# A change to a kernel

A Trainium2 kernel in raw Bass. Each change is traced through the code before it is run; then its result is given, and at the end why.

## The inputs

From the reference program:

~~~python
kernel_name = 'mk_flamingo_gated_d1_seqx_r4_6d0349'
~~~

The reference program's inputs, by name, type and shape:

~~~text
x: float32 [4, 512, 256]
ctx_1024: float32 [4, 1024, 256]
g_xattn: float32 [1]
g_ffn: float32 [1]
L0_xattn_Wq: float32 [256, 256]
L0_xattn_bq: float32 [256]
L0_xattn_Wk: float32 [256, 256]
L0_xattn_bk: float32 [256]
L0_xattn_Wv: float32 [256, 256]
L0_xattn_bv: float32 [256]
L0_xattn_Wo: float32 [256, 256]
L0_xattn_bo: float32 [256]
L0_ffn_gate_w: float32 [256, 8]
L0_ffn_gate_b: float32 [8]
L0_ffn_sw1: float32 [1, 256, 512]
L0_ffn_sb1: float32 [1, 512]
L0_ffn_sw2: float32 [1, 256, 256]
L0_ffn_sb2: float32 [1, 256]
L0_ffn_rw1: float32 [8, 256, 512]
L0_ffn_rb1: float32 [8, 512]
L0_ffn_rw2: float32 [8, 256, 256]
L0_ffn_rb2: float32 [8, 256]
~~~

## The kernel

This version passes the check below. Parts that the changes do not touch are left out, as marked.

~~~python
import math
from contextlib import ExitStack
import concourse.bass as bass
from concourse import mybir
F32 = mybir.dt.float32
F32R = mybir.dt.float32r
BF16 = mybir.dt.bfloat16
I32 = mybir.dt.int32
U32 = mybir.dt.uint32
ALU = mybir.AluOpType
ACT = mybir.ActivationFunctionType
X_AXIS = mybir.AxisListType.X
P = 128
NB, NQ, NK, D = 4, 512, 1024, 256
NH, DH = 16, 16
# ... lines 16 to 18 left out
HG = 4
NG = NH // HG
UNITS = NB * NG
TERMS = ((0, 0), (0, 1), (1, 0), (1, 1), (0, 2), (2, 0))
SROWS = len(TERMS) * DH
MROWS = SROWS + 3
# ... lines 25 to 32 left out
ROW = 272
# ... lines 34 to 45 left out
def build(nc, x, ctx_in, gates, wqkv, bqkv, wo, bo, gate_w, gate_b, wexp, b1, b2, ident, tri, out):
# ... lines 47 to 56 left out
    with ExitStack() as es:
        sb = lambda name, shape, dt=F32, st=es: st.enter_context(nc.sbuf_tensor(name, shape, dt))
        ps = lambda name, shape, st=es: st.enter_context(nc.psum_tensor(name, shape, F32))
        sem = lambda name: es.enter_context(nc.semaphore(name))
# ... lines 61 to 71 left out
        b2_p = sb("b2_p", [NE, 3, D], BF16, sP)
        sP.close()
        sb("early_weights", [P, EARLY, WU, UNIT], F32R)
        strip = nc.alloc_sbuf_tensor_at("strip", [MROWS - SROWS, HG, NQ], BF16, offset=W0 + 8192)
# ... lines 76 to 101 left out
        z_names = [("a_in", [P, QT, D], F32), ("zT0", [P, 2, DT, BLK], F32R), ("wo_s", [P, DT, D], F32),
                   ("aT", [P, DT, BLK], F32), ("zT1", [P, 2, DT, BLK], F32R), ("zT2", [P, 2, DT, BLK], F32R),
                   ("zx012", [P, 3, QT, ROW], F32),
# ... lines 105 to 118 left out
        a_in, zT0, wo_s, aT, zT1, zT2, zx012, pt, small, cmp, rank, chosen, before, held, uone, slf, slot_f, slot_u, nt2, tok, spare = (
# ... lines 120 to 126 left out
        b_names = [("pr", [P, 4, HG, NQ], F32), ("vt", [P, NG, KT, HG * VW], F32), ("osb", [P, NQ], F32),
# ... lines 128 to 134 left out
        msb = sb("msb", [HG * QT, 2, 3, P], BF16, sB)
# ... lines 136 to 138 left out
        zx3 = sb("zx3", [P, QT, ROW])
# ... lines 140 to 158 left out
        kq_at = W0 + (LU + (LATE - NG) * WU) * 4 * UNIT
        assert kq_at >= B_END
        kq = nc.alloc_sbuf_tensor_at("kq", [MROWS, NG, HG * (NK + NQ)], BF16, offset=kq_at)
        kst = kq[:, :, 0:HG * NK].rearrange("r u (h t) -> r u h t", h=HG)
        qst = kq[:, :, HG * NK:].rearrange("r u (h t) -> r u h t", h=HG)
# ... lines 164 to 183 left out
        c_in = sem("c_in"); v_ld = [sem(f"unit_v_in{s}") for s in range(NG)]
# ... lines 185 to 195 left out
        unit_ld = [sem(f"unit_in{s}") for s in range(NG)]
        m_ld = [sem(f"max_in{s}") for s in range(NG)]
        m_full = sem("m_full"); m_free = sem("m_free")
        mt_full = sem("mt_full"); mt_copied = sem("mt_copied"); mt_split = sem("mt_split"); m_chain = sem("m_chain"); none_ok = sem("none_ok")
# ... lines 200 to 204 left out
        pool_c = sem("pool_chain"); w_ok = sem("w_ok")
        b1_st = sem("b1_rows_stored"); last_ld = sem("last_rows_in"); b1_ld = sem("b1_rows_in"); less_ok = sem("less_last_row"); ones_z = sem("ones_beside_rows")
        a_ld = sem("a_in"); at_full = sem("at_full"); at_ok = sem("at_ok")
        tail_c = sem("tail_in"); bo_in = sem("bo_in"); b_in = sem("bias_in"); bt_full = sem("bias_turned"); bt_ok = sem("bias_turn_copied"); bp_ok = sem("bias_parts"); bp_c = sem("bias_chain"); io_c = sem("index_chain"); bp_st = sem("bias_stored")
        xb_ok = sem("x_biased"); u_ok = sem("prefix_ok")
        wo_full = sem("wo_full"); wo_taken = sem("wo_taken"); zn_ok = sem("zn_ok"); zt_full = sem("zt_full")
# ... lines 211 to 237 left out
        def zx(b):
            return zx012[:, b] if b < 3 else zx3
# ... lines 240 to 246 left out
            return nc.values_load_multi_w_load_instructions(
                tab[0:1, at:at + n], engines=(engine,), min_val=16, max_val=16 * TAB)[1]
        T_W, T_E, T_ROW, T_WAIT = NR, NR + TAB, NR + 2 * TAB, NR + 3 * TAB
        TILES = HG * QT
        FIRST = 12
        REST = TILES - FIRST
        AHEAD = TILES + FIRST
        MAX_TURN = 2
        MAX_COPY = 3
        LEAD = 2
        EARLY_PLACES = [(NB - 2, 1, place) for place in ("v1", "v3", "f0", "f1")]
        EARLY_PLACES += [(NB - 2, 2, place) for place in ("f0", "f1")]
        EARLY_PLACES += [(NB - 1, c, place) for c in range(2) for place in ("v1", "v2", "v3", "f0", "f1")]
        def early_tiles(b, c, place):
            if not isinstance(b, int):
                return []
            return [i for i, where in enumerate(EARLY_PLACES) if where == (b, c, place)]
        TAIL = KT * (UNITS - 2) + 2 + LEAD
        ROUTER_AT = KT * (NG - 2) + 3
        def score_bank(s, j):
            if isinstance(s, int) and s >= TAIL and j >= 2:
                return psM[:, 1, (j - 2) * NQ:(j - 1) * NQ]
            return psS[:, j % 2]
        def router_stage(u, k, last):
            stage = KT * u + k - ROUTER_AT
            return stage if last and stage >= 0 else None
        def max_tiles(u, step):
            for j in (2 * step, 2 * step + 1):
                yield (j, 1, FIRST + j) if j < REST else (j, 2, j - REST)
        def bias_of(c, m):
            return bq_s[:, 0 if c == 2 else 1, m:m + 1]
        def exists(last, u):
            return not last or u < NG
        block = es.enter_context(nc.Block())
        @block.sync
        def _(sp):
            sp.dma_start(ctxt[:, 0], ctx_in[0, :, 0:BLK].rearrange("(k p) t -> p k t", p=P)).then_inc(ctx_ld[0], 16)
            sp.dma_start(idn[:], ident).then_inc(idn_in, 16)
            sp.dma_start(wA_raw[:, 1:3], wqkv[:, 1:3]).then_inc(wkv_in, 16)
            sp.dma_start(ctxt[:, 1], ctx_in[0, :, BLK:2 * BLK].rearrange("(k p) t -> p k t", p=P)).then_inc(ctx_ld[1], 16)
            sp.dma_start(wA_raw[:, 0], wqkv[:, 0]).then_inc(wq_in, 16)
            sp.dma_start(xs[:, 0:QT, :], x[0].rearrange("(t p) d -> p t d", p=P)).then_inc(x0_in, 16)
            sp.dma_start(tg_in[:], gates).then_inc(consts, 16)
            sp.dma_start(bq_s[:], bqkv).then_inc(consts, 16)
            sp.dma_start(gw_raw[:], gate_w).then_inc(consts, 16)
            sp.dma_start(gb_s[:], gate_b).then_inc(consts, 16)
            sp.dma_start(trimask[:], tri).then_inc(consts, 16)
            sp.dma_start(b1_s[:], b1).then_inc(b_in, 16)
            sp.dma_start(b2_r[:], b2).then_inc(b_in, 16)
            for b in range(1, NB):
                sp.dma_start(xs[:, b * QT:(b + 1) * QT, :],
                             x[b].rearrange("(t p) d -> p t d", p=P)).then_inc(x_in, 16)
            def stores(b, load_next, beside=None):
                if load_next:
                    for h in range(2):
                        sp.wait_ge(t_split, 6 * b + 2 * h + 2)
                        sp.dma_start(ctxt[:, h], ctx_in[b + 1, :, h * BLK:(h + 1) * BLK].rearrange(
                            "(k p) t -> p k t", p=P)).then_inc(ctx_ld[h], 16)
                for c in range(3):
                    if c == 1 and beside:
                        beside()
                    if c < 2:
                        for s in range(2):
                            slot = 2 * c + s
                            sp.wait_ge(v_taken, 2 + 4 * b + slot + 1)
                            sp.dma_start(v_pad[b, 2 * slot:2 * slot + 2].rearrange("t p c -> p t c"),
                                         vst[:, slot].rearrange("p t h v -> p t (h v)")).then_inc(v_st[slot], 16)
                    for m in range(DT):
                        sp.wait_ge(k_ok, 2 + 6 * b + 2 * c + m + 1)
                        dst = q_parts[b] if c == 2 else k_parts[b, :, :, c * BLK:(c + 1) * BLK]
                        sp.dma_start(dst[:, m * P:(m + 1) * P, :].rearrange("s p t -> p s t"),
                                     parts[:, c, m]).then_inc(qk_st[c], 16)
            def load_unit(b, u):
                for t, (qp, kp) in enumerate(TERMS):
                    rows = slice(t * DH, (t + 1) * DH)
                    heads = slice(u * HG * DH, (u + 1) * HG * DH)
                    sp.dma_start(qst[rows, u], q_parts[b, qp, heads, :].rearrange("(h d) t -> d h t", d=DH)
                                 ).then_inc(unit_ld[u], 16)
                    sp.dma_start(kst[rows, u], k_parts[b, kp, heads, :].rearrange("(h d) t -> d h t", d=DH)
                                 ).then_inc(unit_ld[u], 16)
# ... lines 327 to 335 stand in the diff
                load_unit(0, 0)
            sp.wait_ge(strip_ok, 1)
            for u in range(NG):
                for half in range(2):
                    sp.dma_start(kst[SROWS:MROWS, u, :, half * BLK:(half + 1) * BLK], strip[:]).then_inc(ones_k, 16)
            stores(0, True)
            stores(1, True, first_unit)
# ... lines 343 to 353 stand in the diff
            load_values(0, 0)
            load_values(0, 1)
            load_unit(0, 2)
            load_values(0, 2)
            load_unit(0, 3)
            load_values(0, 3)
            for c in range(3):
                sp.wait_ge(qk_st[c], 32 + 32 * NB)
            for s in range(4):
                sp.wait_ge(v_st[s], 16 + 16 * NB)
            def late_weights(e, nth):
                if nth:
                    sp.wait_ge(wl_ld, 16 * nth)
# ... lines 367 to 375 stand in the diff
                    load_values(b + 1, u)
                if last:
                    return
                sp.wait_ge(o_taken, 4 * b + u + 2)
                sp.dma_start(attn[b, :, :, u * HG * DH:(u + 1) * HG * DH], ast[:, u % 2]).then_inc(a_st[u % 2], 16)
            sp.wait_ge(bt_ok, 1)
            sp.dma_start(b1_rows.rearrange("e (m p) -> (e m) p", p=P), b1_t[:]).then_inc(b1_st, 16)
            sp.wait_ge(bp_ok, 1)
            for s in range(3):
                sp.dma_start(b2_parts[s].rearrange("(e d) -> e d", d=D), b2_p[:, s]).then_inc(bp_st, 16)
            with sp.Fori(0, NB - 1) as b:
                for u in range(NG):
                    unit_dmas(b, u, False)
            for s in range(2):
                sp.wait_ge(a_st[s], 16 + 16 * (UNITS - NG) // 2)
            sp.dma_start(a_in[:], attn[0]).then_inc(a_ld, 16)
            def load_output(b):
                sp.wait_ge(at_full, b)
                sp.dma_start(a_in[:], attn[b]).then_inc(a_ld, 16)
            sp.wait_ge(wp_st, 32 * LATE)
            for u in range(NG):
                if u == 2:
                    load_output(1)
                unit_dmas(NB - 1, u, True)
                if u:
                    sp.wait_ge(s_full, HG * KT * (UNITS - NG + u))
                    late_weights(LATE - NG + u - 1, u - 1)
                if u == 2:
                    load_output(2)
            sp.wait_ge(s_full, HG * KT * UNITS)
            late_weights(LATE - 1, NG - 1)
            sp.wait_ge(pv_done, 4 + KT * UNITS)
            sp.wait_ge(bp_st, 16 * 3)
            sp.wait_ge(b2_ok, 1)
            sp.dma_start(b2_sh[0:3], b2_parts[:, NR * D:NE * D]).then_inc(b2_in, 16)
            late_weights(0, NG)
            sp.wait_ge(o_taken, UNITS + 1)
            sp.wait_ge(at_full, NB)
            for e in range(1, LATE - NG):
                late_weights(e, NG + e)
            sp.wait_ge(fill_ok, 2)
            spare_rows = zs[NR * REGION:SLOTS].rearrange("(k p) c -> p k c", p=P)
            sp.dma_start(spare_rows[:, :, 0:264], fill[:, 0:264].unsqueeze(1).to_broadcast([P, SPARES, 264])).then_inc(fill_st, 16)
            sp.dma_start(spare_rows[:, :, 264:272], spare_ids).then_inc(fill_st, 16)
            def store_base(b):
                sp.wait_ge(y_taken, b + 1)
                sp.dma_start(acc[b * NQ:(b + 1) * NQ].rearrange("(t p) d -> p t d", p=P),
                             xs[:, b * QT:(b + 1) * QT]).then_inc(base_st, 16)
            sp.wait_ge(tab_ok, 1)
            for e in range(0, NR, 4):
                for row in table(mybir.EngineType.SP, e, 4, SLOTS - P):
                    sp.dma_start(zs[bass.ds(row, P)], fill).then_inc(fill_st, 16)
            store_base(0)
            sp.wait_ge(brow_ok, 1)
            sp.dma_start(brow2[0:3], b2_parts.rearrange("s (e c) -> s e c", e=NE)).then_inc(brow_ld, 16)
            store_base(1)
            sp.wait_ge(sc_last, 16 * 2 * QT)
            sp.wait_ge(fill_st, 16 * (2 + NR))
            sp.wait_ge(tab_ok, 2)
            sp.wait_ge(added, 16)
            def load_tile(i):
                if i >= ZG:
                    sp.wait_ge(ry_ok, i - ZG + 1)
                    sp.wait_ge(id_ok, i - ZG + 1)
                row, = table(mybir.EngineType.SP, T_ROW + i, 1, SLOTS - P)
                sp.dma_start(zg[:, i % ZG], zs[bass.ds(row, P)]).then_inc(zg_ld[i % ZG], 16)
            for i in range(4):
                load_tile(i)
            store_base(2)
            store_base(3)
            for i in range(4, TILES_R):
                load_tile(i)
            sp.wait_ge(added, 16 * (TILES_R + 1))
            for b in range(NB):
                sp.dma_start(out[b].rearrange("(p r) d -> p (r d)", p=P),
                             acc[b * NQ:(b + 1) * NQ].rearrange("(p r) d -> p (r d)", p=P)).then_inc(out_st, 16)
            sp.wait_ge(out_st, 16 * NB)
        @block.gpsimd
        def _(pool):
            for s, n in ((f_full, 6), (f_taken, 2), (k_ok, 2), (v_taken, 2), (m_free, 2), (e_done, 2),
                         (pv_done, 4), (o_taken, 1)):
                pool.sem_inc(s, n)
            for c in range(3):
                pool.sem_inc(qk_st[c], 32)
            for s in range(4):
                pool.sem_inc(v_st[s], 16)
            for s in range(2):
                pool.sem_inc(a_st[s], 16)
            nc.gpsimd.memset(none[:], 0.0).then_inc(none_ok, 1)
            pool.wait_ge(none_ok, 1)
            nc.gpsimd.memset(vst[:, :, :, :, DH:VW].rearrange("p a b h v -> p (a b h) v"), 0.0).then_inc(pool_c, 1)
            pool.wait_ge(pool_c, 1)
            nc.gpsimd.memset(vst[:, :, :, :, DH:DH + 1].rearrange("p a b h v -> p (a b h) v"), 1.0).then_inc(pads, 1)
            pool.wait_ge(pads, 1)
            nc.gpsimd.memset(strip[:], 1.0).then_inc(strip_ok, 1)
            def split_max(n, parity):
                pool.wait_ge(mt_copied, n + 1)
                nc.gpsimd.tensor_tensor(msb[:, parity, 0], mcp[:], none[:].to_broadcast([HG * QT, P]), ALU.subtract).then_inc(m_chain, 1)
                pool.wait_ge(m_chain, 3 * n + 1)
                nc.gpsimd.tensor_tensor(mcp[:], mcp[:], msb[:, parity, 0], ALU.subtract).then_inc(m_chain, 1)
                pool.wait_ge(m_chain, 3 * n + 2)
                nc.gpsimd.tensor_tensor(msb[:, parity, 1], mcp[:], none[:].to_broadcast([HG * QT, P]), ALU.subtract).then_inc(m_chain, 1)
# ... lines 478 to 483 stand in the diff
                        pool.wait_ge(r_ok, 6 * b + 2 * c + m + 1)
                        nc.gpsimd.tensor_tensor(parts[:, c, m, 2], kf[:, m], parts[:, c, m, 1],
                                                ALU.subtract).then_inc(k_ok, 1)
            pool.wait_ge(z_ok, 1)
            nc.gpsimd.dma_start(wraw[:, 0], wexp[raw_of(NE - 1)]).then_inc(raw_ld[0], 16)
            nc.gpsimd.dma_start(wraw[:, 1], wexp[raw_of(NE - 2)]).then_inc(raw_ld[1], 16)
            with pool.Fori(0, NB) as b:
                third_parts(b)
            split_max(0, 0)
            pool.wait_ge(ones_k, 16 * 2 * NG)
            for c in range(3):
                pool.wait_ge(qk_st[c], 32 + 32 * NB)
            for s in range(4):
                pool.wait_ge(v_st[s], 16 + 16 * NB)
            pool.wait_ge(f_full, 6 + 6 * NB)
            pool.wait_ge(b_in, 32)
            nc.gpsimd.tensor_copy(b2_p[:, 0], b2_r[:]).then_inc(bp_c, 1)
            pool.wait_ge(bp_c, 1)
            nc.gpsimd.tensor_tensor(b2_r[:], b2_r[:], b2_p[:, 0], ALU.subtract).then_inc(bp_c, 1)
            pool.wait_ge(bp_c, 2)
            nc.gpsimd.tensor_copy(b2_p[:, 1], b2_r[:]).then_inc(bp_c, 1)
            pool.wait_ge(bp_c, 3)
            nc.gpsimd.tensor_tensor(b2_p[:, 2], b2_r[:], b2_p[:, 1], ALU.subtract).then_inc(bp_ok, 1)
            pool.wait_ge(bp_ok, 1)
            nc.gpsimd.iota(tok[:], pattern=[[P, NB * QT]], base=0, channel_multiplier=1).then_inc(io_c, 1)
            nc.gpsimd.iota(spare[:], pattern=[[P, 1 + SPARES]], base=NB * NQ, channel_multiplier=1).then_inc(io_c, 1)
            nc.gpsimd.iota(i_raw[:, 0:NR], pattern=[[REGION // P, NR]], base=0, channel_multiplier=0).then_inc(io_c, 1)
            nc.gpsimd.iota(i_raw[:, NR:NR + P], pattern=[[1, P]], base=0, channel_multiplier=-1).then_inc(io_c, 1)
            pool.wait_ge(io_c, 4)
            nc.gpsimd.tensor_copy(before[:, 0], i_raw[:, 0:NR]).then_inc(u_ok, 1)
            nc.gpsimd.memset(uone[:, 1], 1.0).then_inc(u_ok, 1)
            nc.gpsimd.tensor_scalar(uone[:, 0], i_raw[:, NR:NR + P], 0.0, None, ALU.is_gt).then_inc(u_ok, 1)
            def load_tail():
                nc.gpsimd.dma_start(wo_s[:], wo).then_inc(tail_c, 16)
                nc.gpsimd.dma_start(bo_s, bo).then_inc(bo_in, 16)
            def scale_bias():
                pool.wait_ge(bo_in, 16)
                pool.wait_ge(tanh_ok, 1)
                nc.gpsimd.tensor_tensor(bo_s, bo_s, tg[:, 0:1].to_broadcast([P, D]), ALU.mult).then_inc(u_ok, 1)
                pool.wait_ge(u_ok, 4)
            def bias_x(b):
                rows = xs[:, b * QT:(b + 1) * QT]
                nc.gpsimd.tensor_tensor(rows, rows, bo_s.unsqueeze(1).to_broadcast([P, QT, D]),
                                        ALU.add).then_inc(xb_ok, 1)
            def raw_at(e):
                return raw2[:] if e % 2 else wraw[:, 0]
            def last_row_at(nth):
                return aT[:, nth % 2]
            def last_row_in(nth, e):
                nc.gpsimd.dma_start(last_row_at(nth), wexp[raw_of(e), P - 1:P, 2 * FF:4 * FF].to_broadcast([P, 2 * FF])).then_inc(last_ld, 16)
            def less_last_row(nth, e, raw):
                if nth == 0:
                    pool.wait_ge(b1_st, 16)
                nc.gpsimd.dma_start(raw[P - 1:P, 2 * FF:4 * FF], b1_rows[raw_of(e):raw_of(e) + 1]).then_inc(b1_ld, 16)
                pool.wait_ge(last_ld, 16 * (nth + 1))
                nc.gpsimd.tensor_tensor(raw[:, 0:2 * FF], raw[:, 0:2 * FF], last_row_at(nth), ALU.subtract).then_inc(less_ok, 1)
                nc.gpsimd.tensor_tensor(raw[0:P - 1, 2 * FF:4 * FF], raw[0:P - 1, 2 * FF:4 * FF], last_row_at(nth)[0:P - 1],
                                        ALU.subtract).then_inc(less_ok, 1)
                pool.wait_ge(less_ok, 2 * nth + 2)
                pool.wait_ge(b1_ld, 16 * (nth + 1))
            def prepare(nth, e, r):
                hi, lo = (wall[:, w_at(e) + 12 * part:w_at(e) + 12 * (part + 1)].rearrange("p u c -> p (u c)")
                          for part in range(2))
                nc.gpsimd.tensor_copy(hi, wraw[:, r]).then_inc(pool_c, 1)
                pool.wait_ge(pool_c, 1 + nth + 1)
                nc.gpsimd.tensor_tensor(lo, wraw[:, r], hi.bitcast(F32), ALU.subtract).then_inc(w_ok, 1)
                pool.wait_ge(w_ok, nth + 1)
            def stage(e):
                raw, hi = raw_at(e), wraw[:, 1]
                pool.wait_ge(raw_ld[0], 16 * (2 + e))
                less_last_row(1 + e, e, raw)
                if e:
                    pool.wait_ge(wp_st, 32 * e)
                nc.gpsimd.tensor_copy(hi.bitcast(F32R), raw).then_inc(wp_hi, 1)
                pool.wait_ge(wp_hi, e + 1)
                nc.gpsimd.tensor_tensor(raw.bitcast(F32R), raw, hi, ALU.subtract).then_inc(wp_ok, 1)
                pool.wait_ge(wp_ok, e + 1)
                nc.gpsimd.dma_start(w_parts[e, :, 0:WCOLS], hi).then_inc(wp_st, 16)
                nc.gpsimd.dma_start(w_parts[e, :, WCOLS:2 * WCOLS], raw).then_inc(wp_st, 16)
                if e + 1 < LATE:
                    raw_in(e + 1)
            def raw_in(e):
                nc.gpsimd.dma_start(raw_at(e), wexp[raw_of(e)]).then_inc(raw_ld[0], 16)
                last_row_in(1 + e, e)
            for n in range(UNITS - 1):
                if n >= UNITS - NG:
                    bias_x(n - UNITS + NG)
                split_max(n + 1, (n + 1) % 2)
                if n == EARLY:
                    load_tail()
                elif n == 2 + LATE:
                    scale_bias()
                if n < EARLY:
                    pool.wait_ge(raw_ld[n], 16)
                    if n == 0:
                        last_row_in(0, NE - 2)
                    else:
                        less_last_row(0, NE - 2, wraw[:, 1])
                    prepare(n, NE - 1 - n, n)
                    if n == 1:
                        raw_in(0)
                elif n < 2 + LATE:
                    stage(n - 2)
# ... lines 587 to 594 stand in the diff
                            out=zs[:, :],
                            out_offset=bass.IndirectOffsetOnAxis(ap=slot_u[:, b, k * QT + t:k * QT + t + 1], axis=0),
# ... lines 597 to 602 stand in the diff
            nc.gpsimd.memset(fill, 0.0).then_inc(fill_c, 1)
            pool.wait_ge(fill_c, 1)
            nc.gpsimd.tensor_copy(fill[:, 264:272].bitcast(U32), spare[:, 0:1].to_broadcast([P, 8])).then_inc(fill_ok, 1)
            nc.gpsimd.tensor_copy(spare_ids.bitcast(U32), spare[:, 1:1 + SPARES].unsqueeze(2).to_broadcast([P, SPARES, 8])).then_inc(fill_ok, 1)
            pool.wait_ge(fill_ok, 2)
            nc.gpsimd.dma_start(acc[NB * NQ:].rearrange("(k p) d -> p k d", p=P),
                                fill[:, 0:D].unsqueeze(1).to_broadcast([P, 1 + SPARES, D])).then_inc(added, 16)
            nc.gpsimd.iota(row_i[:, 0:16], pattern=[[P, 16]], base=0, channel_multiplier=0).then_inc(io_c, 1)
            nc.gpsimd.iota(row_i[:, 16:16 + TAB], pattern=[[1, TAB]], base=0, channel_multiplier=0).then_inc(io_c, 1)
            nc.gpsimd.iota(row_i[:, 16 + TAB:64], pattern=[[REGION, NR]], base=0, channel_multiplier=0).then_inc(io_c, 1)
# ... lines 613 to 618 stand in the diff
            nc.gpsimd.memset(brow2[:].rearrange("p e c -> p (e c)").bitcast(F32), 0.0).then_inc(brow_ok, 1)
            pool.wait_ge(base_st, 16 * NB)
            pool.wait_ge(tab_ok, 3)
            for i in range(TILES_R):
                if i % 4 == 0:
                    waits = add_waits(mybir.EngineType.Pool, T_WAIT + i, 4)
                pool.wait_ge(ry_ok, i + 1)
                pool.wait_ge(id_ok, i + 1)
                pool.wait_ge(added, waits[i % 4])
                nc.gpsimd.indirect_dma_start(
                    out=acc[:, :], out_offset=bass.IndirectOffsetOnAxis(ap=ids[:, i:i + 1], axis=0),
                    in_=ysb[:, i % YB], in_offset=None, bounds_check=NB * NQ + (1 + SPARES) * P - 1, compute_op=ALU.add,
                    engine_sem=issued).then_inc(added, 16)
        @block.scalar
        def _(act):
            def sqrt_of(n):
                act.wait_ge(var_ok, n)
                nc.scalar.activation(std[:], veps[:], ACT.Sqrt).then_inc(std_ok, 1)
            def weights_high(part):
                nc.scalar.copy(wAH[:, part].rearrange("p a k c -> p (a k c)"),
                               wA_raw[:, part].rearrange("p a k c -> p (a k c)")).then_inc(wA_hi, 1)
            act.wait_ge(wkv_in, 16)
            weights_high(slice(1, 3))
            def high(b, c):
                act.wait_ge(f_full, 6 * b + 2 * c + 2)
                if c < 2:
                    act.wait_ge(ctx_ld[c], 16 * (b + 1))
                for k in range(DT):
                    if c == 2:
                        act.wait_ge(t_full, 2 * b + k + 1)
                    nc.scalar.copy(tH[:, c, k], psT[:, k] if c == 2 else ctxt[:, c, k]).then_inc(t_hi, 1)
            def biased(b, c):
                for m in range(DT):
                    act.wait_ge(f_full, 6 + 6 * b + 2 * c + m + 1)
                    act.wait_ge(qk_st[c], 32 * (b + 1))
                    nc.scalar.activation(parts[:, c, m, 0], psF[:, m], ACT.Identity,
                                         bias=bias_of(c, m)).then_inc(f_hi, 1)
            def second_parts(b, c):
                for m in range(DT):
                    act.wait_ge(f_taken, 2 + 6 * b + 2 * c + m + 1)
                    nc.scalar.copy(parts[:, c, m, 1], kf[:, m]).then_inc(r_ok, 1)
            def values(b, c):
                for s in range(2):
                    slot = 2 * c + s
                    act.wait_ge(v_full, 4 * b + slot + 1)
                    act.wait_ge(v_st[slot], 16 * (b + 1))
                    nc.scalar.copy(vst[:, slot, :, :, 0:DH], psV[:, s].rearrange("p t (h d) -> p t h d", d=DH)
                                   ).then_inc(v_taken, 1)
            def phase_a(b, last):
                values(b, 0)
                biased(b, 0)
                high(b, 2)
                second_parts(b, 0)
                values(b, 1)
                biased(b, 1)
                if not last:
                    high(b + 1, 0)
                    sqrt_of(b + 2)
                second_parts(b, 1)
                biased(b, 2)
                if not last:
                    high(b + 1, 1)
                second_parts(b, 2)
            def copy_max(n, parity):
                act.wait_ge(mt_full, n + 1)
                nc.scalar.copy(mcp[:], psO[0:TILES, parity, 0:P]).then_inc(mt_copied, 1)
            high(0, 0)
            high(0, 1)
            act.wait_ge(wq_in, 16)
            weights_high(slice(0, 1))
            sqrt_of(1)
            act.wait_ge(consts, 16 * 5)
            act.wait_ge(consts, 16 * 5)
            act.wait_ge(pads, 1)
            with act.Fori(0, NB - 1) as b:
                phase_a(b, False)
            phase_a(NB - 1, True)
            copy_max(0, 0)
            nc.scalar.activation(tg[:], tg_in[:], ACT.Tanh).then_inc(tanh_ok, 1)
            def exponentials(s, slot, j):
# ... lines 699 to 705 left out
            def unit_exps(b, u, last):
                n = 4 * b + u
                for k in range(KT):
                    ahead = exists(last, u + (k + LEAD) // KT)
                    for j in range(HG):
                        if ahead:
                            exponentials(8 * n + k + LEAD, (k + LEAD) % 4, j)
                        if k == MAX_COPY and j == 0 and exists(last, u + 1):
                            act.wait_ge(mt_split, n + 1)
# ... lines 715 to 725 left out
            def r_high(b):
                act.wait_ge(zt_full, b + 1)
# ... lines 728 to 741 left out
            with act.Fori(0, NB - 1) as b:
                for u in range(NG):
                    unit_exps(b, u, False)
            for u in range(NG):
# ... lines 746 to 814 left out
        def _(dve):
# ... lines 816 to 908 left out
            def reduce_tile(t, parity, i):
                dve.wait_ge(m_full, t + 1)
                V.tensor_reduce(mneg[:, parity, i:i + 1], psM[:, i % 2], X_AXIS, ALU.max,
# ... lines 912 to 916 left out
            def unit(b, u, last):
                n = 4 * b + u
                links = B1 + U_LINKS * n
                for k in range(KT):
                    for j, off, i in max_tiles(u, k):
                        if exists(last, u + off):
# ... lines 923 to 956 left out
            def r_scale(b):
# ... lines 958 to 964 left out
                for t in range(QT):
                    last = V.tensor_scalar(zx(b)[:, t, 0:D], xs[:, b * QT + t], mv[:, t, 0:1], rstd[:, t:t + 1],
# ... lines 967 to 978 left out
            def r_choose(b):
# ... lines 980 to 995 left out
                V.tensor_scalar(zx(b)[:, :, D:D + NR], pt[:, 3], tg[:, 1:2], None, ALU.mult)
                V.tensor_copy(zx(b)[:, :, D + NR:ROW].bitcast(U32),
# ... lines 998 to 1054 left out
            with dve.Fori(0, NB - 1) as b:
                for u in range(NG):
# ... lines 1057 to 1060 left out
            for u in range(NG):
# ... lines 1062 to 1128 left out
        def _(pe):
# ... lines 1130 to 1137 left out
            def turn_max(n, parity, tiles, first=False):
# ... lines 1139 to 1141 left out
                tr(psO[0:TILES, parity, 0:P], mneg[:, parity], idn[:]).then_inc(mt_full, 1)
            def early(b, c, place):
                for i in early_tiles(b, c, place):
# ... lines 1145 to 1150 left out
                    for half in range(2):
                        last = mm(psE[:, half * BLK:(half + 1) * BLK],
                                  qst[0:SROWS, 0, h, qt * P:(qt + 1) * P],
                                  kst[0:SROWS, 0, h, half * BLK:(half + 1) * BLK], start=True, stop=True)
# ... lines 1155 to 1194 left out
            def max_tile(t, slot, i):
                h, qt = divmod(i, QT)
                pe.wait_ge(m_free, t + 1)
                for half in range(2):
                    last = mm(psM[:, i % 2, half * BLK:(half + 1) * BLK],
                              qst[0:SROWS, slot, h, qt * P:(qt + 1) * P],
                              kst[0:SROWS, slot, h, half * BLK:(half + 1) * BLK], start=True, stop=True)
                last.then_inc(m_full, 1)
            def score_tile(s, slot, kt, j):
# ... lines 1204 to 1212 left out
                mm(score_bank(s, j), kst[:, slot, j, kt * P:(kt + 1) * P], qst[:, slot, j], start=True,
# ... lines 1214 to 1216 left out
            pe.wait_ge(ones_k, 16 * 2 * NG)
            pe.wait_ge(unit_ld[1], 16 * 12)
            BEFORE = 5
            for i in range(FIRST):
                max_tile(TILES + i, 1, i)
                if i == BEFORE:
                    pe.wait_ge(m_ld[0], 48)
# ... lines 1224 to 1237 left out
            def unit(b, u, last):
                n = 4 * b + u
                for k in range(KT):
                    nxt, kt = divmod(k + LEAD, KT)
                    slot = (u + nxt) % NG
                    ahead = exists(last, u + nxt)
                    tiles = [(j, off, i) for j, off, i in max_tiles(u, k) if exists(last, u + off)]
                    if ahead and kt == 0:
                        pe.wait_ge(m_ld[slot], 48 * (b + 1 + (u + 1) // NG))
# ... lines 1247 to 1254 left out
                    for j, off, i in tiles:
                        if off == 2 and i == 0:
                            pe.wait_ge(unit_ld[(u + 2) % NG], 16 * 12 * (b + 1 + (u + 2) // NG))
                        max_tile(AHEAD + TILES * n + j, (u + off) % NG, i)
                    if k == MAX_TURN and exists(last, u + 1):
# ... lines 1260 to 1293 left out
            def r_turn(b):
# ... lines 1295 to 1297 left out
                for k in range(DT):
                    for t in range(QT):
                        last = tr(psX[:, k, t * P:(t + 1) * P], zx(b)[:, t, k * P:(k + 1) * P], idn[:])
                last.then_inc(zt_full, 1)
# ... lines 1302 to 1341 left out
            with pe.Fori(0, NB - 1) as b:
                for u in range(NG):
                    unit(b, u, False)
            for u in range(NG):
# ... lines 1346 to 1497 left out
~~~

## The check

Each version is built for the chip and then run in the instruction-level simulator with its race detector on. The run must end, and the outputs must be finite and agree with the reference within bounds. A version can fail by a data race, a semaphore race, a deadlock, NaN or inf, wrong values, a read of memory that it has not written, or a refusal by the build. The simulator fills memory that was never written with NaN and refuses most reads of bytes that still belong to an earlier tile.

## Change 1, to the kernel above

~~~diff
--- before.py
+++ after.py
@@ -327,9 +327,6 @@
             def load_values(b, u):
                 sp.dma_start(vt[:, u], v_pad[b, :, :, u * HG * VW:(u + 1) * HG * VW].rearrange("k p c -> p k c")
                              ).then_inc(v_ld[u], 16)
-            def load_max(b, u):
-                for s in range(3):
-                    sp.dma_start(qst[SROWS + s:SROWS + s + 1, u], msb[:, u % 2, s, :]).then_inc(m_ld[u], 16)
             def first_unit():
                 for c in range(3):
                     sp.wait_ge(qk_st[c], 32 + 32)
@@ -343,11 +340,7 @@
             for b in range(2, NB - 1):
                 stores(b, True)
             load_unit(0, 1)
-            def first_max():
-                sp.wait_ge(mt_split, 1)
-                load_max(0, 0)
             stores(NB - 1, False)
-            first_max()
             sp.wait_ge(f_full, 6 + 6 * NB)
             for s in range(4):
                 sp.wait_ge(v_st[s], 16 + 16)
@@ -367,9 +360,6 @@
                 sp.dma_start(wall[:, w_at(e):w_at(e) + WU].rearrange("p u c -> p (u c)").bitcast(F32),
                              w_parts[e]).then_inc(wl_ld, 16)
             def unit_dmas(b, u, last):
-                if exists(last, u + 1):
-                    sp.wait_ge(mt_split, 4 * b + u + 2)
-                    load_max(b, (u + 1) % NG)
                 if not last:
                     sp.wait_ge(pv_done, 4 + KT * (4 * b + u + 1))
                     load_unit(b + 1, u)
@@ -478,6 +468,10 @@
                 pool.wait_ge(m_chain, 3 * n + 3)
                 nc.gpsimd.tensor_tensor(msb[:, parity, 2], mcp[:], msb[:, parity, 1], ALU.subtract
                                         ).then_inc(mt_split, 1)
+                pool.wait_ge(mt_split, n + 1)
+                u = n % NG
+                for s in range(3):
+                    nc.gpsimd.dma_start(qst[SROWS + s:SROWS + s + 1, u], msb[:, parity, s, :]).then_inc(m_ld[u], 16)
             def third_parts(b):
                 for c in range(3):
                     for m in range(DT):
@@ -587,8 +581,7 @@
             bias_x(NB - 1)
             def scatter(b):
                 pool.wait_ge(sl_ok, b + 1)
-                nc.gpsimd.memset(zx(b)[:, :, D - 1:D], 1.0).then_inc(ones_z, 1)
-                pool.wait_ge(ones_z, b + 1)
+                pool.wait_ge(ones_z, b // 3 + 1)
                 for k in range(2):
                     for t in range(QT):
                         nc.gpsimd.indirect_dma_start(
@@ -597,6 +590,8 @@
                             in_=zx(b)[:, t], in_offset=None, bounds_check=SLOTS - 1).then_inc(sc_done if b < NB - 1 else sc_last, 16)
             pool.wait_ge(pv_done, 4 + KT * UNITS)
             nc.gpsimd.memset(b2_sh[:], 0.0).then_inc(b2_ok, 1)
+            pool.wait_ge(zt_full, 3)
+            nc.gpsimd.memset(zx012[:, :, :, D - 1:D].rearrange("p b t o -> p (b t) o"), 1.0).then_inc(ones_z, 1)
             scatter(0)
             scatter(1)
             pool.wait_ge(wp_st, 32 * LATE)
@@ -613,6 +608,8 @@
             pool.wait_ge(io_c, 7)
             nc.gpsimd.tensor_copy(rowc[:], row_i).then_inc(u_ok, 1)
             scatter(2)
+            pool.wait_ge(zt_full, 4)
+            nc.gpsimd.memset(zx3[:, :, D - 1:D], 1.0).then_inc(ones_z, 1)
             scatter(3)
             pool.wait_ge(h_full, 6)
             pool.wait_ge(sc_done, 16 * 2 * QT * (NB - 1))
~~~

### Trace

1. The diff, hunk by hunk.
 - `load_max` on SP is removed (reads `msb`, writes `qst[96:99, u]`, increments `m_ld[u]`).
 - `first_max` and its `sp.wait_ge(mt_split, 1)` are removed.
 - In `unit_dmas`, the wait `mt_split >= 4*b+u+2` and its load are removed.
 - `split_max` on Pool now waits for `mt_split >= n+1` and issues the three row DMAs on `m_ld[n % NG]`.
 - `scatter` loses its own memset and waits for `ones_z >= b//3 + 1`.
 - Before `scatter(0)`: wait `zt_full >= 3`, memset column D-1 of all of `zx012`.
 - Before `scatter(3)`: wait `zt_full >= 4`, memset of that column in `zx3`.

2. Counts of `m_ld`. `split_max` runs for n = 0 and then for n+1 = 1..15, so 16 units, each adding 3*16 = 48 to slot n % 4. PE waits for `m_ld[0] >= 48` before unit 0. In unit(b,u) it waits for `48*(b+1+(u+1)//NG)`: b=0, u=0 gives 48 on slot 1; b=0, u=3 gives 96 on slot 0 for unit 4; b=3, u=2 gives 192 on slot 3 for unit 15. Each total is reached exactly. The parity passed is (n+1)%2, and the old source was `msb[:, u % 2]` for slot u; with NG = 4 the two agree.

3. Does the DMA read `msb` before the last part has landed? The third part increments `mt_split`, and the new `pool.wait_ge(mt_split, n + 1)` stands before the DMAs. Parts 0 and 1 are covered by the `m_chain` waits at 3n+1 and 3n+3. This covers the spread over Q7 cores as well.

4. Can `split_max(n+2)` overwrite `msb[:, parity]` while unit n's DMAs still read it? It waits for `mt_copied >= n+3`, which comes from ACT's `copy_max` after `mt_full >= n+3`. PE issues that turn at k = 2 of unit n+1. Before the scores of unit n, PE has waited for the full `m_ld` of unit n. For n = 0: `m_ld[0] >= 48` precedes unit 0, and turn 2 comes in unit 1. The reads are closed by PE's own wait, not by issue order on Pool's queue.

5. Can the new DMA overwrite `qst[96:99, slot]` while the scores of unit n-4 still read it? The chain `mt_full` → `mt_copied` → `mt_split` begins with PE's turn for unit n, in unit n-1, after all score tiles of unit n-4. The Trainium skill's TensorE page states that matmuls start and complete in program order, so those reads are over. The max tiles read rows `0:SROWS` only, `load_unit` writes rows 0..95, and the strip DMAs write `kst`. No bytes are shared.

6. What did SP's removed waits protect? In `unit_dmas(b,u)` the remaining `pv_done >= 4 + KT*(4b+u+1)` covers unit n's score reads of slot u. At k = 6 of unit n (6+LEAD = 8, kt = 0) PE waits for `m_ld` of unit n+1, which implies `mt_split >= n+2`; the final `pv_done` of unit n comes at k = 7. The removed wait was therefore implied for the load of `a_in` after b = 2 too. In the last batch `unit_dmas` now does nothing. `load_output` has `at_full`, and `late_weights` has `s_full`, which covers the units whose slots are overwritten.

7. The removed `mt_split >= 1` stood before `load_values(0, 0)`, which writes `vt` over phase-A memory. Which phase-A accesses might now be open? `stores(NB-1, False)` waits for `k_ok` up to 2+18+4+1+1 = 26, the last of Pool's third parts; each of these needs `r_ok` (ACT's last second part), and that needs `f_taken` (DVE). It also waits for the last `v_taken`. `f_full >= 30` covers PE's projections. ACT's last phase-A instruction, `second_parts(b, 2)`, is inside that chain. The old `mt_split >= 1` did not cover the final stores either: `biased(3, c)` waits for `qk_st >= 128`, one batch short of 160. The first maxima read rows of `kq` and write `mneg`, neither of which is `vt`. Any later DVE phase-A access is in lines left out; the printed ones are closed.

8. Legality of the moved DMA. Both sides are SBUF and BF16, with no cast, no PSUM and no transpose. The same access patterns were accepted from SP. The skill's DMA page gives SWDGE all 16 increments whatever the shape, so 16 per DMA holds.

9. The ones column. Who writes and reads `zx(b)[:, :, D-1]`? `r_scale(b)` on DVE writes `0:D`; `r_turn(b)` on PE transposes it and increments `zt_full` on the last transpose. `zt_full >= 3` therefore means batches 0, 1 and 2 have been written and turned, so the memset neither changes router input nor is overwritten. `zt_full >= 4` does the same for `zx3`.

10. Is dropping `sl_ok` before the memset harmful? DVE may still be running `r_choose(2)`, which writes columns `D:D+NR` and `D+NR:ROW`, from 256 up; the memset touches column 255 only. The bytes are disjoint. The scatters still wait for `sl_ok >= b+1`, which covers those columns. Hidden DVE readers of column 255 cannot be judged; the printed lines have none.

11. `ones_z` values. b = 0, 1, 2 wait for 1; b = 3 waits for 2. There are two memsets, in order, and the second precedes `scatter(3)`. No other printed line waits on `ones_z`. The rearrange `p b t o -> p (b t) o` merges strides QT*ROW and ROW, which are contiguous for the pair, and gives 12 columns per partition.

12. Can `zt_full >= 3` deadlock Pool? Pool has by then set `b2_ok`, issued `bias_x(3)` and finished all the splits. SP's `load_output(1)` and `load_output(2)` come in the last unit loop, before SP's `fill_ok` wait, the first that needs Pool to pass this point. Scatter completion `sc_done` is waited for on Pool only, in the printed lines. Batch 2's turn therefore has no printed dependence on `scatter(0)`. `zt_full >= 4` follows `fill_ok` and `rowc`, so it also closes.

13. Weighing. No certain fault appears. The riskiest new access is the memset over `zx012` ahead of `sl_ok`; `pool.wait_ge(zt_full, 3)` together with the disjoint columns closes it. Next is the earlier `load_values(0, 0)`, closed by the last `k_ok`, `v_taken` and `f_full`. The remaining doubt is in left-out DVE and PE lines. The forecast is that the version passes.

Verdict before the run: it passes the check (chance of passing: 80 in 100).

### Result

The version failed with a data race.

~~~text
RaceCondition: Single-core race (core 0)
WRITE(wall_50) without proper synchronization with prior op READ(b2_p) that updates bias_stored to 16, but this WRITE only waited on bias_stored >= 0. The prior op is SDMA packets on HWDGE queue of SP (qSPDynamicHW) engines 0,1,2,3,4,5,6,7,8 (#123 on engine 0).
Prior Instruction I-242 :  SP DMACopy wait:S[bias_parts]>=1 out=[dt.bfloat16@b2_parts_set:[[256, 9], [1, 256]]] in=[dt.bfloat16@b2_p_set:[[768, 9], [1, 256]]] queue=qSPDynamicHW mode=Copy oob_is_err=True cce_op=AluOpType.bypass single_packet=False ant_dge_precooked=True  update:S[bias_stored]+=16
Current Instruction I-1093 :  PL TensorCopy wait:S[b1_rows_in]>=16 out=[dt.float32r@wall_50_set:[[45568, 128], [1, 1536]]] in=[dt.float32@wraw_set+1536:[[3072, 128], [1, 1536]]]  update:S[pool_chain]++1
~~~

## Trying a fix

The prior op, I-242, is SP's store of `b2_p[:, 0]` to `b2_parts`, which raises `bias_stored` to 16. The current op, I-1093, waits for `b1_rows_in` >= 16: the first copy of `prepare(1, NE - 2, 1)`, writing weights over the freed `b2_p`. Pool counts nothing of `bp_st`. Before the change, SP issued `load_max(0, 1)` behind the three stores; within a ring its writes follow their reads. PE waited for `m_ld[1]` in unit 0, then turned unit 2's maxima, and `split_max(2)` preceded `prepare(1)`. Removing `load_max(b, (u + 1) % NG)` from SP cut that chain. Pool needs all three stores, 48, before this copy. `b1_st`, already awaited, belongs to an earlier DMA. Waiting in the `n == 1` branch keeps the row DMAs on Pool.

~~~diff
--- before.py
+++ after.py
@@ -574,4 +574,5 @@
                     else:
                         less_last_row(0, NE - 2, wraw[:, 1])
+                        pool.wait_ge(bp_st, 16 * 3)
                     prepare(n, NE - 1 - n, n)
                     if n == 1:
~~~

Three stores add 48 in all, so the wait closes every read of `b2_p` before both writes of `prepare(1)`. SP issues them after `bt_ok` and `bp_ok`; Pool gives the latter earlier and already waits for the preceding `b1_st`, so no new cycle appears. The earlier `load_values(0, 0)` drew no report. What remains is a later fault that this one hid, likely in left-out tiles or around the early memset of `zx012`. Chance of passing: 77 in 100.

The patched version passed the check.

The run confirms that the added wait clears the reported pair and that no further report was behind it; the patched version was not run on a chip. The patch cures the fault: three stores of 16 make 48, before `prepare` overwrites their source. Pool's row DMAs and both moved memsets stay. The wait gives up only the freedom to start that copy, and the Pool work behind it, before the stores are complete. No other printed place needs mending.

## Why change 1 failed

The Trainium skill's DMA page decides it: on one engine's queue a later descriptor's completion shows that earlier ones have finished reading; across queues it grants no such thing, and it names the completion semaphore as the ordering a kernel author has. The old cover was SP's row DMA behind the stores, and it also needed that DMA to use the stores' engines. On a chip nothing printed orders the changed pair, so a late store could read overwritten bytes; not run.

The trace in hindsight. Step 6 went wrong. It asked "What did SP's removed waits protect?" and tested only the waits. The moved DMAs were themselves a signal: their completion, issued from SP's queue, also vouched for the reads of the stores in front of them. Step 8 treated the change of queue as a question of operand legality and increments only.

The printed code shows it: the `bp_st` stores stand just before the `Fori` that calls `unit_dmas`; in the failing version the only printed wait on `bp_st` is SP's own, after the last unit; and `sP.close()` comes between `b2_p` and `early_weights`. No step visited `prepare` or `b2_p`. Step 13 therefore ranked the wrong accesses as the riskiest and placed the remaining doubt in left-out DVE and PE lines, although both instructions of the race are printed SP and Pool lines. SP's remaining `load_unit(1, 0)` cannot replace the cover, since PE first waits for it in unit 2, after the turn that releases `prepare` at n = 1.

Steps 3, 4 and 5, on the moved DMA's own source and destination, hold: its own bytes were safe, and what it had ordered for others was not.

To carry over. When a DMA moves from one issuing queue to another, list the earlier DMAs on the old queue whose finished reads were known only through its semaphore, and check that each reuse of their source bytes is still ordered after those reads, by their own semaphore or by another chain that covers them.
